# A change to a kernel

A Trainium2 kernel in raw Bass. Each change is traced through the code before it is run; then its result is given, and at the end why.

## The inputs

From the reference program:

~~~python
kernel_name = 'mk_flamingo_gated_d1_seqx_r8_f01f62'
~~~

The reference program's inputs, by name, type and shape:

~~~text
x: float32 [4, 256, 256]
fside_BxS2xS2_0: float32 [4, 256, 256]
ctx_1024: float32 [4, 256, 128]
g_xattn: float32 [1]
g_ffn: float32 [1]
L0_ffn_expert_wealth: float32 [8]
L0_ffn_conf_W: float32 [8, 256]
L0_ffn_conf_b: float32 [8]
L0_ffn_base_gate: float32 [256, 896]
L0_ffn_base_up: float32 [256, 896]
L0_ffn_base_down: float32 [896, 256]
L0_ffn_gate_A: float32 [8, 256, 64]
L0_ffn_gate_B: float32 [8, 64, 896]
L0_ffn_up_A: float32 [8, 256, 64]
L0_ffn_up_B: float32 [8, 64, 896]
L0_ffn_down_A: float32 [8, 896, 64]
L0_ffn_down_B: float32 [8, 64, 256]
~~~

## The kernel

This version passes the check below. Parts that the changes do not touch are left out, as marked.

~~~python
from contextlib import ExitStack
import concourse.bass as bass
from concourse import mybir
ALU = mybir.AluOpType
ACT = mybir.ActivationFunctionType
F32 = mybir.dt.float32
F32R = mybir.dt.float32r
I32 = mybir.dt.int32
U32 = mybir.dt.uint32
BF16 = mybir.dt.bfloat16
AX_X = mybir.AxisListType.X
P = 128
EPS = 1e-6
LN_EPS = 1e-5
QMAX = 127.0
ROUND = 1.5 * 2.0 ** 23
BIG = 3.0e38
GE = 1
def pair_tiles(pairs, groups):
    return (pairs + groups * (P - 1)) // P
def products_of(m):
    def split_product(outs, hi, lo, whi, wlo, first, last):
        n = len(outs)
        for i in range(n):
            m.matmul(outs[i], hi, whi[i], start=first, stop=False, skip_group_check=True)
        for i in range(n):
            m.matmul(outs[i], hi, wlo[i], start=False, stop=False, skip_group_check=True)
        for i in range(n):
            ins = m.matmul(outs[i], lo, whi[i], start=False, stop=last, skip_group_check=True)
        return ins
    return split_product
def build(nc, x, fside, ctxw, g_xattn, g_ffn, wealth, conf_W, conf_b,
          base_gate, base_up, base_down, gate_A, gate_B, up_A, up_B, down_A, down_B, xn, gun, yg, out):
    NB, S, H = x.shape
    I2 = ctxw.shape[2]
    E, _, R = gate_A.shape
    I = base_gate.shape[1]
    ER = E * R
    SCALING = 16.0 / 64.0
    TB = S // P
    NT = NB * TB
    HC, EC, IC = H // P, ER // P, I // P
    IH = I // 2
    K = 2
    NG = K * NT
    PAIRS = NG * P
    G = E // GE
    GR = GE * R
    PT = pair_tiles(PAIRS, G)
# ... lines 50 to 52 left out
    xa_rows = nc.dram_tensor("projected", [NB * S * E, P], F32, kind="Internal").ap()
    stack = ExitStack()
    with stack:
        def sem(name):
            return stack.enter_context(nc.semaphore(name))
        def sb(name, shape, dt=F32, scope=stack):
            return scope.enter_context(nc.sbuf_tensor(name, shape, dt))
        def ps(name, shape, dt=F32, scope=stack):
            return scope.enter_context(nc.psum_tensor(name, shape, dt))
# ... lines 62 to 68 left out
        RING, RW = 4, 512
# ... lines 70 to 83 left out
        with part1:
            def s1(name, shape, dt=F32):
                return sb(name, shape, dt, part1)
# ... lines 87 to 154 left out
            with quant:
# ... lines 156 to 159 left out
                early = ExitStack()
                with early:
                    confT = sb("confT", [E, NB, S], F32, early)
                atrow = sb("atrow", [P, NG, P], BF16, quant)
        part2 = ExitStack()
        with part2:
            def s2(name, shape, dt=F32):
                return sb(name, shape, dt, part2)
            xin = s2("xin", [P, 2, P])
            xz_hi = s2("xz_hi", [P, 2, P], F32R)
            zT, xaT_hi = xz_hi[:, 0, :], xz_hi[:, 1, :]
            xaT_lo = s2("xaT_lo", [P, P], F32R)
            WBe_hi = s2("WBe_hi", [P, I], F32R)
            WBe_lo = s2("WBe_lo", [P, I], F32R)
            gb = s2("gb", [P, I])
            hbuf = s2("hbuf", [P, I])
            hT_hi = s2("hT_hi", [P, IC, P], F32R)
            hT_lo = s2("hT_lo", [P, IC, P], F32R)
            zb = s2("zb", [P, 2, R])
            yb = s2("yb", [P, H])
            WdB_hi = s2("WdB_hi", [P, E, H], F32R)
            WdB_lo = s2("WdB_lo", [P, E, H], F32R)
            bin_ = s2("bin", [P, 2, 2, I])
        base_scope.close()
        wd_scope = ExitStack()
        with wd_scope:
            Wd_hi = sb("Wd_hi", [P, IC, H + GR], F32R, wd_scope)
            Wd_lo = sb("Wd_lo", [P, IC, H + GR], F32R, wd_scope)
        part3 = ExitStack()
        with part3:
            yr = sb("yr", [P, K, NT, H], F32, part3)
        psum = ExitStack()
        with psum:
            A = [ps(f"bank{i}", [P, 512], F32, psum) for i in range(8)]
        X2 = [A[3], A[4], A[5], A[7]]
        psum = ExitStack()
        with psum:
            Ab = [ps(f"bankb{i}", [P, 1024], BF16, psum) for i in range(8)]
        psum = ExitStack()
# ... lines 199 to 201 left out
            pT = ps("pT", [P, 2, 512], F32, psum)
# ... lines 203 to 232 left out
        d_xin, d_y = [sem("d_xin0"), sem("d_xin1")], sem("d_y")
        d_bin = [sem("d_bin0"), sem("d_bin1")]
        s_gadd, s_uadd = sem("s_gadd"), sem("s_uadd")
        s_xzT, s_xzhi, s_xalo, s_WBe = sem("s_xzT"), sem("s_xzhi"), sem("s_xalo"), sem("s_WBe")
        s_exp, s_silu, s_h = sem("s_exp"), sem("s_silu"), sem("s_h")
        s_hT, s_hhi, s_hlo = sem("s_hT"), sem("s_hhi"), sem("s_hlo")
        s_Wd = sem("s_Wd")
        s_down, s_zc, s_zlo, s_y, s_yc = sem("s_down"), sem("s_zc"), sem("s_zlo"), sem("s_y"), sem("s_yc")
# ... lines 241 to 244 left out
        def view(n):
            return raw[:, n % RING, :]
        def add(moves, hi, lo, width):
            chunks.append((moves, hi, lo, width))
        def add_rows(source, hi, lo):
            for i in range(2):
                cols = slice(i * IH, (i + 1) * IH)
                add([(view(len(chunks))[:, 0:IH], source[:, cols])], hi[:, cols], lo[:, cols], IH)
# ... lines 253 to 260 left out
        CH_A = len(chunks)
# ... lines 262 to 266 left out
        CH_B = len(chunks)
# ... lines 268 to 270 left out
        CH_1 = len(chunks)
        for c0 in range(0, IC, 2):
            c1 = min(c0 + 2, IC)
            w = (c1 - c0) * H
            add([(view(len(chunks))[:, 0:w].rearrange("p (c h) -> p c h", h=H),
                  base_down[c0 * P:c1 * P, :].rearrange("(c p) h -> p c h", p=P))],
                Wd_hi[:, c0:c1, 0:H], Wd_lo[:, c0:c1, 0:H], w)
        CH_2 = len(chunks)
        for e in range(0, E, 2):
            to = view(len(chunks)).rearrange("p (e h) -> p e h", e=2)
            src = down_B[e:e + 2].rearrange("e r h -> r e h")
            add([(to[0:R], src), (to[R:P], src)], WdB_hi[:, e:e + 2, :], WdB_lo[:, e:e + 2, :], 2 * H)
        NCH = len(chunks)
        landed = []
        for n in range(NCH):
            landed.append((landed[n - RING] if n >= RING else 0) + 16 * len(chunks[n][0]))
        ITEMS = 3 * NT
        def item(n):
            return (n // 2, n % 2) if n < 2 * NT else (n - 2 * NT, 2)
        pZ, pX = pT[:, 1, 0:P], pT[:, 1, P:2 * P]
        def results(b, k):
            g0 = (k * NT + TB * b) * P
            return yg[g0:g0 + TB * P, :].rearrange("(t p) h -> p t h", p=P)
        def factors_bank(b, w):
            return A[4] if b == 0 and w == 1 else A[b]
        block = stack.enter_context(nc.Block())
        @block.sync
        def _(sp):
            xv = x.rearrange("b (j p) h -> p (b j) h", p=P)
            for b in range(NB):
                sp.dma_start(xs_all[:, 2 * b:2 * b + 2, :], xv[:, 2 * b:2 * b + 2, :]).then_inc(d_x[b], 16)
            for n, (moves, _, _, _) in enumerate(chunks):
                if n >= RING:
                    sp.wait_ge(s_wlo, n - RING + 1)
                for dst, src in moves:
                    sp.dma_start(dst, src).then_inc(d_raw[n % RING], 16)
            sp.wait_ge(d_y, 16 * PT)
            for b in range(NB):
                for k in range(K):
# ... lines 310 to 316 left out
        def _(pool):
# ... lines 318 to 339 left out
            def split_lo(n):
                _, hi, lo, width = chunks[n]
                src = raw[:, n % RING, 0:width]
                if n >= CH_1:
                    src = src.rearrange("p (c h) -> p c h", h=H)
                pool.wait_ge(s_whi, n + 1)
                g.tensor_tensor(lo, src, hi, ALU.subtract).then_inc(s_wlo, 1)
            lo_done = [0]
            def lo(count):
                for _ in range(count):
                    split_lo(lo_done[0])
                    lo_done[0] += 1
            def spread(n, factors):
                return (diag[:, 0:n, :], ident[:, :].unsqueeze(1).to_broadcast([P, n, P]), factors.unsqueeze(2).to_broadcast([P, n, P]),
                        ALU.mult)
# ... lines 355 to 393 left out
            def gather(j):
                if j >= 2:
                    pool.wait_ge(s_xzT, j - 1)
                g.indirect_dma_start(out=xin[:, j % 2, :], out_offset=None, in_=xa_rows,
                                     in_offset=bass.IndirectOffsetOnAxis(ap=xrow[:, j:j + 1], axis=0)).then_inc(d_xin[j % 2], 16)
            def gather_base(j):
                if j >= 2:
                    pool.wait_ge(s_gadd, j - 1)
                    pool.wait_ge(s_uadd, j - 1)
                g.indirect_dma_start(out=bin_[:, j % 2].rearrange("p a i -> p (a i)"), out_offset=None, in_=gun,
                                     in_offset=bass.IndirectOffsetOnAxis(ap=tok[:, j:j + 1], axis=0)).then_inc(d_bin[j % 2], 16)
            def scatter(j):
                pool.wait_ge(s_yc, j + 1)
                g.indirect_dma_start(out=yg, out_offset=bass.IndirectOffsetOnAxis(ap=dest[:, j:j + 1], axis=0),
                                     in_=yb[:, :], in_offset=None).then_inc(d_y, 16)
            pool.wait_ge(s_plan, 1)
            pool.wait_ge(s_share, 3)
            pool.wait_ge(s_made, ITEMS)
            for i in range(3):
                pool.wait_ge(d_bn[i], 16 * ITEMS // 3)
            for j in range(2):
                gather(j)
                gather_base(j)
            lo(NCH - CH_2)
            for j in range(2, PT + 3):
                if j < PT:
                    gather(j)
                    gather_base(j)
                if j >= 3:
                    scatter(j - 3)
            for b in range(0, NB, 2):
                pool.wait_ge(s_out1, TB * (b + 1))
                pool.wait_ge(s_second, b // 2 + 1)
                bt = slice(TB * b, TB * (b + 1))
                g.tensor_tensor(xs_all[:, bt, :], xs_all[:, bt, :], yr[:, 1, bt, :], ALU.add).then_inc(s_sum[b], 1)
        @block.scalar
        def _(act):
            a = nc.scalar
            wv = fside.rearrange("b (j p) h -> p b j h", p=P)
# ... lines 433 to 441 left out
            a.dma_start(gin[:, 1:2], g_ffn.rearrange("(a e) -> a e", a=1).to_broadcast([P, 1])).then_inc(d_small, 16)
            def split(count, end=CH_1):
                for _ in range(count):
                    if done[0] >= end:
                        break
                    n = done[0]
                    _, hi, _, width = chunks[n]
                    src = raw[:, n % RING, 0:width]
                    if n >= CH_1:
                        src = src.rearrange("p (c h) -> p c h", h=H)
                    act.wait_ge(d_raw[n % RING], landed[n])
                    a.copy(hi, src).then_inc(s_whi, 1)
                    done[0] += 1
            done = [0]
# ... lines 456 to 461 left out
            def integers(b, clip, read, made, to, frm):
                act.wait_ge(clip, b + 1)
                if b >= 2:
                    act.wait_ge(read, b - 1)
                a.activation(to, frm, ACT.Identity, bias=rounder[:, 1:2]).then_inc(made, 1)
            def row_copy(b, made, used, copied):
                act.wait_ge(made, b + 1)
                if b >= 2:
                    act.wait_ge(used, b - 1)
                a.copy(wrow[:, b % 2, :], A[6 + b % 2][:, 0:S]).then_inc(copied, 1)
            act.wait_ge(s_rounder, 2)
            a.activation(warm[:, :], ones[:, 0:1], ACT.Silu).then_inc(s_warm, 1)
# ... lines 474 to 496 left out
            for step in range(NB + 2):
# ... lines 498 to 506 left out
                if 0 <= b < NB:
                    act.wait_ge(s_q2Tp, b + 1)
                    if b >= 2:
                        act.wait_ge(s_mm2, b - 1)
                    a.copy(q2T[:, b % 2], Ab[b % 2][:, 0:2 * S].rearrange("p (a s) -> p a s", a=2)).then_inc(s_q2T, 1)
                    row_copy(b, s_cbc, s_deq2, s_crow)
                    if b < 2:
                        split(2)
            def x2_hi(b):
                act.wait_ge(s_x2Tp, b + 1)
                a.copy(x2T_hi[:, b].rearrange("p c s -> p (c s)"), X2[b][:, :]).then_inc(s_x2hi, 1)
            act.wait_ge(s_q2i, NB)
            for b in range(NB):
# ... lines 520 to 539 left out
            def base_out(t):
                item_out(2 * t)
                item_out(2 * t + 1)
            x2_hi(NB - 1)
            base_out(0)
            for b in range(NB):
                act.wait_ge(s_confT, b + 1)
                a.copy(confT[:, b, :], A[6 - b % 2][0:E, 0:S]).then_inc(s_confTc, 1)
            act.wait_ge(s_logit, 1)
            a.activation(bids[:, :, :], bids[:, :, :], ACT.Sigmoid).then_inc(s_sig, 1)
            split(2)
            base_out(1)
            split(2)
            base_out(2)
            act.wait_ge(s_dif, 1)
            a.activation(share[:, 0, :], dif[:, :], ACT.Sigmoid).then_inc(s_share, 1)
            a.activation(share[:, 1, :], dif[:, :], ACT.Sigmoid, scale=-1.0).then_inc(s_share, 1)
            for t in range(3, NT):
                split(3)
                base_out(t)
            split(CH_1)
            for t in range(NT):
                item_out(2 * NT + t)
                if t < CH_2 - CH_1:
                    split(1, CH_2)
            a.activation(warm[:, :], gates[:, 0:1], ACT.Silu).then_inc(s_warm, 1)
            act.wait_ge(s_plan, 1)
            act.wait_ge(s_share, 3)
            act.wait_ge(s_made, ITEMS)
            for i in range(3):
                act.wait_ge(d_bn[i], 16 * ITEMS // 3)
            def xz_hi_copy(j, z=True, xa=True):
                act.wait_ge(s_xzT, j + 3)
                if xa and not (isinstance(j, int) and j == -2):
                    act.wait_ge(s_exp, j + 2)
                if z and not (isinstance(j, int) and j == 1):
                    act.wait_ge(s_y, j - 1)
                part = slice(0 if z else P, 2 * P if xa else P)
                a.copy(xz_hi[:, :, :].rearrange("p a q -> p (a q)")[:, part], pT[:, 1, part]).then_inc(s_xzhi, 1)
            def expert(j):
                src = gid[0:1, j:j + 1] if isinstance(j, int) else gid[0:1, bass.ds(j, 1)]
                return act.value_load(src, min_val=0, max_val=E - 1)
            def stage_B(j, i, e):
                if isinstance(j, int) and j == 0:
                    act.wait_ge(s_wlo, CH_B)
                else:
                    act.wait_ge(s_exp, j)
                to, w = ((WBe_hi, WB_hi), (WBe_lo, WB_lo))[i]
                a.copy(to[:, :], w[:, bass.ds(e, 1), :].rearrange("p a i -> p (a i)")).then_inc(s_WBe, 1)
            def stage_dA(j, i, e):
                if isinstance(j, int) and j == 0:
                    act.wait_ge(s_wlo, CH_2)
                else:
                    act.wait_ge(s_down, j)
                to, w = ((Wd_hi, WdA_hi), (Wd_lo, WdA_lo))[i]
                a.copy(to[:, :, H:H + GR], w[:, :, bass.ds(e, 1), :].rearrange("p c a r -> p c (a r)")).then_inc(s_Wd, 1)
            def silu(j):
                act.wait_ge(s_gadd, j + 1)
                a.activation(gb[:, :], gb[:, :], ACT.Silu).then_inc(s_silu, 1)
            def h_hi(j, half, first=False):
                act.wait_ge(s_hT, 2 * j + half + 1)
                if not first:
                    act.wait_ge(s_down, j)
                lo_, hi_ = ((0, 4), (4, IC))[half]
                a.copy(hT_hi[:, lo_:hi_, :].rearrange("p c q -> p (c q)"), pT[:, half, 0:(hi_ - lo_) * P]).then_inc(s_hhi, 1)
            def tile(j, first=False, ahead=2):
                h_hi(j, 0, first)
                h_hi(j, 1, first)
                e = expert(j + 2) if ahead == 2 else None
                if ahead == 2:
                    stage_B(j + 2, 0, e)
                if ahead >= 1:
                    silu(j + 1)
                xz_hi_copy(j, not first, ahead == 2)
                if ahead == 2:
                    stage_B(j + 2, 1, e)
                if ahead >= 1:
                    e = expert(j + 1)
                    stage_dA(j + 1, 0, e)
                    stage_dA(j + 1, 1, e)
            e = expert(0)
            stage_B(0, 0, e)
            stage_B(0, 1, e)
            xz_hi_copy(-2, z=False)
            stage_dA(0, 0, e)
            stage_dA(0, 1, e)
            split(NCH - CH_2, NCH)
            e = expert(1)
            stage_B(1, 0, e)
            silu(0)
            xz_hi_copy(-1, z=False)
            stage_B(1, 1, e)
            tile(0, first=True)
            tile(1)
            with act.Fori(2, PT - 2) as j:
                tile(j)
            tile(PT - 2, ahead=1)
            tile(PT - 1, ahead=0)
            xz_hi_copy(PT, xa=False)
            for b in range(0, NB, 2):
                act.wait_ge(d_rows[b][1], 16)
                for t in range(TB * b, TB * (b + 1)):
                    ins = a.activation(yr[:, 1, t, :], yr[:, 1, t, :], ACT.Copy, scale=share[:, 1, t:t + 1])
                ins.then_inc(s_second, 1)
        @block.vector
        def _(dve):
            v = nc.vector
            chains = [0]
            s_chain = sem("s_chain")
            def link(ins):
                ins.then_inc(s_chain, 1)
                chains[0] += 1
                dve.wait_ge(s_chain, chains[0])
# ... lines 653 to 658 left out
            link(ins)
            v.tensor_scalar(mv[:, :, 1], mv[:, :, 1], LN_EPS, None, ALU.add).then_inc(s_var, 1)
            for b in range(NB):
                dve.wait_ge(s_wT, b + 1)
                v.tensor_reduce(amx[:, 1, b, :], A[4 + b][:, :].rearrange("p (c s) -> p c s", c=HC), AX_X, ALU.max,
                                apply_absolute_value=True).then_inc(s_wamax, 1)
            dve.wait_ge(s_std, 1)
            v.reciprocal(rstd[:, :], rstd[:, :]).then_inc(s_rstd, 1)
            dve.wait_ge(s_rstd, 1)
            for t in range(NT):
                v.tensor_scalar(q1[:, t % TB, t // TB, :], xs_all[:, t, :], mv[:, t, 0:1], rstd[:, t:t + 1],
                                ALU.subtract, ALU.mult).then_inc(s_xn, 1)
            for b in range(NB):
                dve.wait_ge(s_xT1, b + 1)
                v.tensor_reduce(amx[:, 0, b, :], A[b][:, :].rearrange("p (c s) -> p c s", c=HC), AX_X, ALU.max,
                                apply_absolute_value=True).then_inc(s_xamax, 1)
            dve.wait_ge(s_xamax, NB)
            dve.wait_ge(s_wamax, NB)
            v.tensor_scalar(amx[:, :, :, :], amx[:, :, :, :], EPS, None, ALU.max).then_inc(s_srs, 1)
            dve.wait_ge(s_srs, 1)
            v.reciprocal(tmp8[:, :, :], amx[:, 1]).then_inc(s_srs, 1)
            dve.wait_ge(s_srs, 2)
            v.tensor_tensor(tmp8[:, :, :], amx[:, 0], tmp8[:, :, :], ALU.mult).then_inc(s_ratio, 1)
            for b in range(NB):
                dve.wait_ge(s_cT, b // 2 + 1)
                v.tensor_reduce(amx2[:, 1, b:b + 1], A[6 + b // 2][:, (b % 2) * S:(b % 2 + 1) * S], AX_X, ALU.max,
                                apply_absolute_value=True).then_inc(s_camax, 1)
            dve.wait_ge(s_sq, 1)
            v.tensor_scalar(s_rs[:, 1], s_rs[:, 1], EPS, None, ALU.max).then_inc(s_srs, 1)
            dve.wait_ge(s_srs, 3)
            v.reciprocal(s_rs[:, 0], s_rs[:, 1]).then_inc(s_srs, 1)
            dve.wait_ge(s_srs, 4)
            def smooth(b):
                dve.wait_ge(s_xn, NT)
                dve.wait_ge(d_w[b], 16)
                for w in range(2):
                    dve.wait_ge(s_bc, 2 * b + 1 + w if b == 0 else 2 * b + 2)
                    qv = q1[:, 2 * w:2 * w + 2, b, :]
                    v.tensor_tensor(qv, qv, factors_bank(b, w)[:, w * H:(w + 1) * H].unsqueeze(1).to_broadcast([P, 2, H]), ALU.mult).then_inc(s_smooth, 1)
                dve.wait_ge(s_smooth, 2 * b + 2)
                v.tensor_reduce(am1[:, b, :], q1[:, :, b, :], AX_X, ALU.max, apply_absolute_value=True).then_inc(s_am1, 1)
                dve.wait_ge(s_am1, b + 1)
                scales(am1[:, b, :], inv1[:, b, :], sc1[:, b, :], s_inv1, b)
            def scales(am, inv, sc, s_inv, b):
                link(v.tensor_scalar(am, am, EPS, None, ALU.max))
                v.tensor_scalar(sc, am, 1.0 / QMAX, None, ALU.mult)
                link(v.reciprocal(inv, am))
                v.tensor_scalar(inv, inv, QMAX, None, ALU.mult).then_inc(s_inv, 1)
            def clip1(b):
                dve.wait_ge(s_scaled, 4 * b + 4)
                qf = q1[:, :, b, :]
                v.tensor_scalar(qf, qf, ROUND + QMAX, ROUND - QMAX, ALU.min, ALU.max).then_inc(s_clip, 1)
            def q1T_copy(b):
                dve.wait_ge(s_q1Tp, b + 1)
                if b >= 2:
                    dve.wait_ge(s_mm1, b - 1)
                v.tensor_copy(q1T[:, b % 2].rearrange("p a c s -> p (a c s)"), Ab[b % 2][:, :]).then_inc(s_q1T, 1)
            def deq1(b):
                dve.wait_ge(s_mm1, b + 1)
                dve.wait_ge(s_wrow, b + 1)
                if b >= 2:
                    dve.wait_ge(s_a, b - 1)
                for j in range(TB):
                    ins = v.scalar_tensor_tensor(out=hq[:, b % 2, j, :], in0=A[4 + b % 2][:, j * S:(j + 1) * S],
                                                 scalar=sc1[:, b, j:j + 1], in1=wrow[:, b % 2, :], op0=ALU.mult, op1=ALU.mult)
                ins.then_inc(s_deq1, 1)
# ... lines 725 to 744 left out
            def smooth2(b):
                dve.wait_ge(s_bc2, b + 1)
                dve.wait_ge(d_c, 16 * NB)
                link(v.tensor_tensor(q2[:, b].rearrange("p (w j) q -> p w j q", w=2), q2[:, b].rearrange("p (w j) q -> p w j q", w=2),
                                     A[b][:, 0:2 * I2].rearrange("p (w q) -> p w q", w=2).unsqueeze(2).to_broadcast([P, 2, 2, I2]),
                                     ALU.mult))
                link(v.tensor_reduce(am2[:, b, :], q2[:, b], AX_X, ALU.max, apply_absolute_value=True))
                scales(am2[:, b, :], inv2[:, b, :], sc2[:, b, :], s_inv2, b)
                dve.wait_ge(s_inv2, b + 1)
                v.tensor_scalar(sc2g[:, b, :], sc2[:, b, 0:2], gates[:, 0:1], None, ALU.mult).then_inc(s_sc2g, 1)
            dve.wait_ge(s_a, NB)
            dve.wait_ge(s_gate, 1)
            def clip2(b):
                dve.wait_ge(s_scaled2, 4 * b + 4)
                qf = q2[:, b].rearrange("p i h -> p (i h)")
                v.tensor_scalar(qf, qf, ROUND + QMAX, ROUND - QMAX, ALU.min, ALU.max).then_inc(s_clip2, 1)
            def x1_norm(b):
                dve.wait_ge(s_std2, b + 1)
                rs = rstd2[:, TB * b:TB * (b + 1)]
                link(v.reciprocal(rs, rs))
                for t in range(TB * b, TB * (b + 1)):
                    v.tensor_scalar(q1[:, t % TB, t // TB, :], xs_all[:, t, :], mv2[:, t, 0:1], rstd2[:, t:t + 1],
                                    ALU.subtract, ALU.mult).then_inc(s_x2, 1)
            def x2_lo(b):
                dve.wait_ge(s_x2hi, b + 1)
                v.tensor_tensor(x2T_lo[:, b].rearrange("p c s -> p (c s)"), X2[b][:, :],
                                x2T_hi[:, b].rearrange("p c s -> p (c s)"), ALU.subtract).then_inc(s_x2lo, 1)
            def x1_rows(b):
                dve.wait_ge(s_mm2, b + 1)
# ... lines 774 to 789 left out
                vs = mv2[:, TB * b:TB * (b + 1), 1]
                v.tensor_scalar(vs, vs, LN_EPS, None, ALU.add).then_inc(s_var2, 1)
            for step in range(NB + 5):
                if step < NB:
# ... lines 794 to 800 left out
                if step == 5:
                    dve.wait_ge(s_cWTp, 1)
                    pc = A[2][:, 0:HC * E].rearrange("p (c e) -> p c e", c=HC)
                    link(v.tensor_copy(cWT_hi[:, :, :], pc))
                    v.tensor_tensor(cWT_lo[:, :, :], pc, cWT_hi[:, :, :], ALU.subtract).then_inc(s_cWT, 1)
                if 0 <= step - 5:
                    x2_lo(step - 5)
            def row(r):
                return rows[:, r, :].unsqueeze(1).to_broadcast([P, NT, E])
            def per_tile(ap):
                return ap.unsqueeze(2).to_broadcast([P, NT, E])
# ... lines 812 to 818 left out
            for k in range(K):
# ... lines 820 to 827 left out
                else:
                    v.tensor_tensor(dif[:, :], best[:, 0, :], best[:, 1, :], ALU.subtract).then_inc(s_dif, 1)
            pick_ = pick[:, :, :, :].rearrange("p k t e -> p (k t) e")
            v.tensor_copy(pickb[:, :, :], pick_).then_inc(s_pickb, 1)
# ... lines 832 to 837 left out
            CNT = NG * G
            def floor_of(out_, in_, plus):
                link(v.tensor_scalar(out_, in_, 1.0 / P, plus - 0.5 + 0.5 / P, ALU.mult, ALU.add))
                link(v.tensor_scalar(out_, out_, ROUND, ROUND, ALU.add, ALU.subtract))
# ... lines 842 to 875 left out
            dve.wait_ge(s_share, 2)
            v.tensor_scalar(share[:, :, :], share[:, :, :], gates[:, 1:2], None, ALU.mult).then_inc(s_share, 1)
            dve.wait_ge(s_plan, 1)
            dve.wait_ge(s_share, 3)
            for i in range(3):
                dve.wait_ge(d_bn[i], 16 * ITEMS // 3)
            def xa_lo(j):
                dve.wait_ge(s_xzhi, j + 1)
                v.tensor_tensor(xaT_lo[:, :], pX, xaT_hi[:, :], ALU.subtract).then_inc(s_xalo, 1)
            def halves(ap):
                return ap.rearrange("p (a i) -> p a i", a=2)
            def g_add(j, slot):
                dve.wait_ge(s_exp, j + 1)
                dve.wait_ge(d_bin[slot], 8 * j + (16, 8)[slot])
                if not (isinstance(j, int) and j == 0):
                    dve.wait_ge(s_h, j)
                v.tensor_tensor(halves(gb[:, :]), pG[:, :, 0:IH], halves(bin_[:, slot, 0, :]), ALU.add).then_inc(s_gadd, 1)
            def u_add(j, slot):
                if not (isinstance(j, int) and j == 0):
                    dve.wait_ge(s_hT, 2 * j)
                v.tensor_tensor(halves(hbuf[:, :]), pU[:, :, 0:IH], halves(bin_[:, slot, 1, :]), ALU.add).then_inc(s_uadd, 1)
            def h_mul(j):
                dve.wait_ge(s_silu, j + 1)
                dve.wait_ge(s_uadd, j + 1)
                v.tensor_tensor(hbuf[:, :], hbuf[:, :], gb[:, :], ALU.mult).then_inc(s_h, 1)
            def h_lo(j, half):
                dve.wait_ge(s_hhi, 2 * j + half + 1)
                lo_, hi_ = ((0, 4), (4, IC))[half]
                v.tensor_tensor(hT_lo[:, lo_:hi_, :].rearrange("p c q -> p (c q)"), pT[:, half, 0:(hi_ - lo_) * P],
                                hT_hi[:, lo_:hi_, :].rearrange("p c q -> p (c q)"), ALU.subtract).then_inc(s_hlo, 1)
            def z_copy(j, par, first=False):
                dve.wait_ge(s_down, j + 1)
                if not first:
                    dve.wait_ge(s_xzT, j + 3)
                v.tensor_scalar(zb[:, :, :], pY[par][:, H:H + GR].unsqueeze(1).to_broadcast([P, 2, R]), SCALING, None,
                                ALU.mult).then_inc(s_zc, 1)
            def z_lo(j):
                dve.wait_ge(s_xzhi, j + 4)
                v.tensor_tensor(zT[R:P, :], pZ[R:P, :], zT[R:P, :], ALU.subtract).then_inc(s_zlo, 1)
            def y_copy(j, par, first=False):
                dve.wait_ge(s_y, j + 1)
                if not first:
                    dve.wait_ge(d_y, 16 * j)
                v.tensor_copy(yb[:, :], pY[par][:, 0:H]).then_inc(s_yc, 1)
            def tile(j, par, first=False, second=False, ahead=2):
                if not first:
                    z_copy(j - 1, 1 - par, second)
                h_lo(j, 0)
                h_lo(j, 1)
                if ahead >= 1:
                    g_add(j + 1, 1 - par)
                    u_add(j + 1, 1 - par)
                if not first:
                    z_lo(j - 1)
                if ahead == 2:
                    xa_lo(j + 2)
                if ahead >= 1:
                    h_mul(j + 1)
                if not first:
                    y_copy(j - 1, 1 - par, second)
            xa_lo(0)
            g_add(0, 0)
            u_add(0, 0)
            xa_lo(1)
            h_mul(0)
            tile(0, 0, first=True)
            tile(1, 1, second=True)
            with dve.Fori(2, PT - 3, 2) as j:
                tile(j, 0)
                tile(j + 1, 1)
            tile(PT - 3, 0)
            tile(PT - 2, 1, ahead=1)
            tile(PT - 1, 0, ahead=0)
            z_copy(PT - 1, 0)
            z_lo(PT - 1)
            y_copy(PT - 1, 0)
            for b in range(NB):
                dve.wait_ge(d_rows[b][0], 16)
                for t in range(TB * b, TB * (b + 1)):
                    v.scalar_tensor_tensor(out=xs_all[:, t, :], in0=yr[:, 0, t, :], scalar=share[:, 0, t:t + 1],
                                           in1=xs_all[:, t, :], op0=ALU.mult, op1=ALU.add).then_inc(s_out1, 1)
                if b % 2:
                    dve.wait_ge(d_rows[b][1], 16)
                    for t in range(TB * b, TB * (b + 1)):
                        dve.wait_ge(s_out1, t + 1)
# ... lines 961 to 964 left out
        def _(pe):
# ... lines 966 to 989 left out
            for b in range(NB):
                for w in range(2):
                    pe.wait_ge(s_diag, 2 * b + w + 1)
                    m.matmul(factors_bank(b, w)[:, w * H:(w + 1) * H], ones[:, :], diag[:, 2 * w:2 * w + 2, :].rearrange("p a q -> p (a q)"),
                             start=True, stop=True).then_inc(s_bc, 1)
            pe.wait_ge(s_camax, NB)
            def products1(b):
                pe.wait_ge(s_q1T, b + 1)
                if b >= 2:
                    pe.wait_ge(s_deq1, b - 1)
                for j in range(TB):
                    for c in range(HC):
                        ins = m.matmul(A[4 + b % 2][:, j * S:(j + 1) * S], q1T[:, b % 2, 0, c, j * P:(j + 1) * P],
                                       q1T[:, b % 2, 1, c, :], start=(c == 0), stop=(c == HC - 1))
                ins.then_inc(s_mm1, 1)
            for b in range(NB):
# ... lines 1006 to 1017 left out
                if b >= 2:
                    pe.wait_ge(s_wrow, b - 1)
                m.matmul(A[6 + b % 2][:, 0:S], ones[:, :], diag[:, 0:2, :].rearrange("p a q -> p (a q)"), start=True, stop=True).then_inc(s_wbc, 1)
            products1(NB - 1)
            pe.wait_ge(s_wrow, NB)
# ... lines 1023 to 1028 left out
            for b in range(NB):
                pe.wait_ge(s_diag2, b + 1)
                m.matmul(A[b][:, 0:2 * I2], ones[:, :], diag[:, 0:2, :].rearrange("p a q -> p (a q)"), start=True, stop=True).then_inc(s_bc2, 1)
            def products2(b):
                pe.wait_ge(s_q2T, b + 1)
                if b >= 2:
                    pe.wait_ge(s_deq2, b - 1)
                for j in range(TB):
                    ins = m.matmul(A[4 + b % 2][:, j * H:(j + 1) * H], q2T[:, b % 2, 0, j * P:(j + 1) * P], q2T[:, b % 2, 1, :],
                                   start=True, stop=True)
                ins.then_inc(s_mm2, 1)
            for b in range(NB):
# ... lines 1041 to 1049 left out
                if b >= 2:
                    pe.wait_ge(s_crow, b - 1)
                m.matmul(A[6 + b % 2][:, 0:S], ones[:, :], diag[:, 0:2, :].rearrange("p a q -> p (a q)"), start=True, stop=True).then_inc(s_cbc, 1)
            products2(NB - 1)
            pe.wait_ge(d_small, 80)
# ... lines 1055 to 1059 left out
            def logits(b):
                if b >= 2:
                    pe.wait_ge(s_confTc, b - 1)
                else:
                    pe.wait_ge(s_cWT, 1)
                for c in range(HC):
                    ins = split_product([A[6 - b % 2][0:E, 0:S]], cWT_hi[:, c, :], cWT_lo[:, c, :],
                                        [x2T_hi[:, b, c, :]], [x2T_lo[:, b, c, :]], c == 0, c == HC - 1)
                ins.then_inc(s_confT, 1)
            def x2_T(b):
                if b == 3:
                    pe.wait_ge(s_crow, NB)
                elif b >= 1:
                    pe.wait_ge(s_deq2, NB - 2 + b)
                pe.wait_ge(s_x2, TB * (b + 1))
                for c in range(HC):
                    for j in range(TB):
                        ins = m.transpose(X2[b][:, c * S + j * P:c * S + (j + 1) * P], q1[:, j, b, c * P:(c + 1) * P], ident[:, :])
                ins.then_inc(s_x2Tp, 1)
# ... lines 1079 to 1099 left out
            def base(t):
                products(2 * t)
                products(2 * t + 1)
# ... lines 1103 to 1108 left out
            for b in range(NB):
                pe.wait_ge(s_x2lo, max(b + 1, 3) if b % 2 else b + 1)
                logits(b)
            pe.wait_ge(s_confTc, NB)
# ... lines 1113 to 1120 left out
            CNT = NG * G
# ... lines 1122 to 1141 left out
            pe.wait_ge(s_plan, 1)
            def expert(j):
                src = gid[0:1, j:j + 1] if isinstance(j, int) else gid[0:1, bass.ds(j, 1)]
                return pe.value_load(src, min_val=0, max_val=E - 1)
            def xa_T(j, par):
                pe.wait_ge(d_xin[par], 8 * j + (16, 8)[par])
                return m.transpose(pX, xin[:, par, :], ident[:, :])
            def expand(j):
                pe.wait_ge(s_xalo, j + 1)
                pe.wait_ge(s_WBe, 2 * (j + 1))
                if not (isinstance(j, int) and j == 0):
                    pe.wait_ge(s_gadd, j)
                    pe.wait_ge(s_uadd, j)
                for i in range(2):
                    cols = slice(i * IH, (i + 1) * IH)
                    for k, (x_, w_) in enumerate(((xaT_hi, WBe_hi), (xaT_hi, WBe_lo), (xaT_lo, WBe_hi))):
                        m.matmul(pG[:, i, 0:IH], x_[0:R, :], w_[0:R, cols], start=(k == 0), stop=(k == 2))
                        ins = m.matmul(pU[:, i, 0:IH], x_[R:P, :], w_[R:P, cols], start=(k == 0), stop=(k == 2))
                ins.then_inc(s_exp, 1)
            def h_T(j, last=False):
                pe.wait_ge(s_h, j + 1)
                if not (isinstance(j, int) and j == 0):
                    pe.wait_ge(s_hlo, 2 * j)
                for half, chunks_ in enumerate((range(0, 4), range(4, IC))):
                    if half and not last:
                        pe.wait_ge(s_xalo, j + 2)
                    if half and not (isinstance(j, int) and j < 2):
                        pe.wait_ge(s_zlo, j - 1)
                    for c in chunks_:
                        ins = m.transpose(pT[:, half, (c % 4) * P:(c % 4 + 1) * P], hbuf[:, c * P:(c + 1) * P], ident[:, :])
                    ins.then_inc(s_hT, 1)
            def down_products(j, par, chunks_):
                if chunks_[0] == 0:
                    pe.wait_ge(s_Wd, 2 * (j + 1))
                    if not (isinstance(j, int) and j < 2):
                        pe.wait_ge(s_yc, j - 1)
                for c in chunks_:
                    if c in (0, 4):
                        pe.wait_ge(s_hlo, 2 * j + 1 + c // 4)
                    ins = split_product([pY[par][:, 0:H + GR]], hT_hi[:, c, :], hT_lo[:, c, :],
                                        [Wd_hi[:, c, :]], [Wd_lo[:, c, :]], c == 0, c == IC - 1)
                if c == IC - 1:
                    ins.then_inc(s_down, 1)
            def z_T(j):
                pe.wait_ge(s_zc, j + 1)
                return m.transpose(pZ, zb[:, :, :].rearrange("p a r -> p (a r)"), ident[:, :])
            def down_B_products(j, par, e):
                pe.wait_ge(s_zlo, j + 1)
                if isinstance(j, int) and j == 0:
                    pe.wait_ge(s_wlo, NCH)
                for i, w in enumerate((WdB_hi, WdB_lo)):
                    ins = m.matmul(pY[par][:, 0:H], zT[:, :], w[:, bass.ds(e, 1), :].rearrange("p a w -> p (a w)"),
                                   start=False, stop=(i == 1), skip_group_check=True)
                ins.then_inc(s_y, 1)
            def tile(j, par, first=False, ahead=2):
                h_T(j, ahead == 0)
                if ahead >= 1:
                    expand(j + 1)
                down_products(j, par, range(0, 4))
                pe.wait_ge(s_hlo, 2 * j + 2)
                if not first:
                    ins = z_T(j - 1)
                if ahead == 2:
                    ins = xa_T(j + 2, par)
                ins.then_inc(s_xzT, 1)
                down_products(j, par, range(4, IC))
                if not first:
                    down_B_products(j - 1, 1 - par, expert(j - 1))
            xa_T(0, 0).then_inc(s_xzT, 1)
            expand(0)
            xa_T(1, 1).then_inc(s_xzT, 1)
            tile(0, 0, first=True)
            tile(1, 1)
            with pe.Fori(2, PT - 3, 2) as j:
                tile(j, 0)
                tile(j + 1, 1)
            tile(PT - 3, 0)
            tile(PT - 2, 1, ahead=1)
            tile(PT - 1, 0, ahead=0)
            z_T(PT - 1).then_inc(s_xzT, 1)
            down_B_products(PT - 1, 0, expert(PT - 1))
_INS = ['x', 'fside_BxS2xS2_0', 'ctx_1024', 'g_xattn', 'g_ffn', 'L0_ffn_expert_wealth', 'L0_ffn_conf_W', 'L0_ffn_conf_b',
        'L0_ffn_base_gate', 'L0_ffn_base_up', 'L0_ffn_base_down', 'L0_ffn_gate_A', 'L0_ffn_gate_B', 'L0_ffn_up_A',
        'L0_ffn_up_B', 'L0_ffn_down_A', 'L0_ffn_down_B']
def kernel(**inputs):
    import numpy as _np
    import concourse.bacc as _bacc
    from concourse import mybir as _mybir
    from concourse.bass_utils import run_bass_kernel_spmd as _run
    nc = _bacc.Bacc("TRN2", target_bir_lowering=False, num_devices=1)
    arrays, args = {}, []
    for name in _INS:
        a = _np.ascontiguousarray(inputs[name])
        arrays[f"in_{name}_dram"] = a
        args.append(nc.dram_tensor(f"in_{name}_dram", a.shape, _mybir.dt.from_np(a.dtype), kind="ExternalInput").ap())
# ... lines 1237 to 1239 left out
    for name, rows, cols in (("normed", tokens, shape[2]), ("base_products", tokens, 2 * inputs['L0_ffn_base_gate'].shape[1]),
                             ("results", pairs + 128 * tiles, shape[2])):
        args.append(nc.dram_tensor(name, [rows, cols], _mybir.dt.float32, kind="Internal").ap())
    args.append(nc.dram_tensor("out_0_dram", shape, _mybir.dt.from_np(_np.dtype('float32')), kind="ExternalOutput").ap())
# ... lines 1244 to 1247 left out
~~~

## The check

Each version is built for the chip and then run in the instruction-level simulator with its race detector on. The run must end, and the outputs must be finite and agree with the reference within bounds. A version can fail by a data race, a semaphore race, a deadlock, NaN or inf, wrong values, a read of memory that it has not written, or a refusal by the build. The simulator fills memory that was never written with NaN and refuses most reads of bytes that still belong to an earlier tile. The race detector takes semaphore waits and drains, with what follows from them, as order. Queue order serves between TensorE's matmuls and transposes, except in the row-tile case below; on another engine it does not order a compute instruction's write after an earlier compute instruction's read, whatever the distance. It also counts as data races, when nothing orders them, two engines on one PSUM bank and 32-partition quadrant, reads included; two matmuls from different row tiles of one tiling mode into one bank and quadrant; and two Pool instructions in which different Q7 cores both read or both write the same 16 partitions, the cores being counted from each operand's start partition. A wait on an engine's compute instruction covers its earlier compute instructions. Most reads of SBUF or PSUM bytes last written under another tensor's name are refused, padding included.

## Change 1, to the kernel above

~~~diff
--- before.py
+++ after.py
@@ -173,8 +173,8 @@
             WBe_lo = s2("WBe_lo", [P, I], F32R)
             gb = s2("gb", [P, I])
             hbuf = s2("hbuf", [P, I])
-            hT_hi = s2("hT_hi", [P, IC, P], F32R)
-            hT_lo = s2("hT_lo", [P, IC, P], F32R)
+            hT_hi = s2("hT_hi", [P, 2, IC, P], F32R)
+            hT_lo = s2("hT_lo", [P, 2, IC, P], F32R)
             zb = s2("zb", [P, 2, R])
             yb = s2("yb", [P, H])
             WdB_hi = s2("WdB_hi", [P, E, H], F32R)
@@ -287,6 +287,12 @@
         ITEMS = 3 * NT
         def item(n):
             return (n // 2, n % 2) if n < 2 * NT else (n - 2 * NT, 2)
+        FIRST, LAST = 4, PT - 3
+        def has(j, ahead):
+            return not isinstance(j, int) or 0 <= j + ahead < PT
+        def wait(engine, s, count):
+            if not isinstance(count, int) or count > 0:
+                engine.wait_ge(s, count)
         pZ, pX = pT[:, 1, 0:P], pT[:, 1, P:2 * P]
         def results(b, k):
             g0 = (k * NT + TB * b) * P
@@ -415,12 +421,12 @@
                 gather(j)
                 gather_base(j)
             lo(NCH - CH_2)
-            for j in range(2, PT + 3):
+            for j in range(2, PT + 4):
                 if j < PT:
                     gather(j)
                     gather_base(j)
-                if j >= 3:
-                    scatter(j - 3)
+                if j >= 4:
+                    scatter(j - 4)
             for b in range(0, NB, 2):
                 pool.wait_ge(s_out1, TB * (b + 1))
                 pool.wait_ge(s_second, b // 2 + 1)
@@ -568,12 +574,13 @@
             act.wait_ge(s_made, ITEMS)
             for i in range(3):
                 act.wait_ge(d_bn[i], 16 * ITEMS // 3)
-            def xz_hi_copy(j, z=True, xa=True):
+            def xz_hi_copy(j):
                 act.wait_ge(s_xzT, j + 3)
-                if xa and not (isinstance(j, int) and j == -2):
-                    act.wait_ge(s_exp, j + 2)
-                if z and not (isinstance(j, int) and j == 1):
-                    act.wait_ge(s_y, j - 1)
+                z, xa = has(j, -2), has(j, 2)
+                if xa:
+                    wait(act, s_exp, j + 2)
+                if z:
+                    wait(act, s_y, j - 2)
                 part = slice(0 if z else P, 2 * P if xa else P)
                 a.copy(xz_hi[:, :, :].rearrange("p a q -> p (a q)")[:, part], pT[:, 1, part]).then_inc(s_xzhi, 1)
             def expert(j):
@@ -596,46 +603,46 @@
             def silu(j):
                 act.wait_ge(s_gadd, j + 1)
                 a.activation(gb[:, :], gb[:, :], ACT.Silu).then_inc(s_silu, 1)
-            def h_hi(j, half, first=False):
+            def h_hi(j, par, half):
                 act.wait_ge(s_hT, 2 * j + half + 1)
-                if not first:
-                    act.wait_ge(s_down, j)
+                wait(act, s_down, j - 1)
                 lo_, hi_ = ((0, 4), (4, IC))[half]
-                a.copy(hT_hi[:, lo_:hi_, :].rearrange("p c q -> p (c q)"), pT[:, half, 0:(hi_ - lo_) * P]).then_inc(s_hhi, 1)
-            def tile(j, first=False, ahead=2):
-                h_hi(j, 0, first)
-                h_hi(j, 1, first)
-                e = expert(j + 2) if ahead == 2 else None
-                if ahead == 2:
+                a.copy(hT_hi[:, par, lo_:hi_, :].rearrange("p c q -> p (c q)"), pT[:, half, 0:(hi_ - lo_) * P]).then_inc(s_hhi, 1)
+            def tile(j, par):
+                if has(j, 0):
+                    h_hi(j, par, 0)
+                    h_hi(j, par, 1)
+                if has(j, -1):
+                    stage_dA(j - 1, 1, expert(j - 1))
+                if has(j, 2):
+                    e = expert(j + 2)
                     stage_B(j + 2, 0, e)
-                if ahead >= 1:
+                if has(j, 1):
                     silu(j + 1)
-                xz_hi_copy(j, not first, ahead == 2)
-                if ahead == 2:
+                if has(j, 2) or has(j, -2):
+                    xz_hi_copy(j)
+                if has(j, 2):
                     stage_B(j + 2, 1, e)
-                if ahead >= 1:
-                    e = expert(j + 1)
-                    stage_dA(j + 1, 0, e)
-                    stage_dA(j + 1, 1, e)
+                if has(j, 0):
+                    stage_dA(j, 0, expert(j))
             e = expert(0)
             stage_B(0, 0, e)
             stage_B(0, 1, e)
-            xz_hi_copy(-2, z=False)
-            stage_dA(0, 0, e)
-            stage_dA(0, 1, e)
-            split(NCH - CH_2, NCH)
+            xz_hi_copy(-2)
             e = expert(1)
             stage_B(1, 0, e)
             silu(0)
-            xz_hi_copy(-1, z=False)
+            xz_hi_copy(-1)
             stage_B(1, 1, e)
-            tile(0, first=True)
-            tile(1)
-            with act.Fori(2, PT - 2) as j:
-                tile(j)
-            tile(PT - 2, ahead=1)
-            tile(PT - 1, ahead=0)
-            xz_hi_copy(PT, xa=False)
+            tile(0, 0)
+            split(NCH - CH_2, NCH)
+            for j in range(1, FIRST):
+                tile(j, j % 2)
+            with act.Fori(FIRST, LAST, 2) as j:
+                tile(j, 0)
+                tile(j + 1, 1)
+            for j in range(LAST, PT + 2):
+                tile(j, j % 2)
             for b in range(0, NB, 2):
                 act.wait_ge(d_rows[b][1], 16)
                 for t in range(TB * b, TB * (b + 1)):
@@ -898,57 +905,51 @@
                 dve.wait_ge(s_silu, j + 1)
                 dve.wait_ge(s_uadd, j + 1)
                 v.tensor_tensor(hbuf[:, :], hbuf[:, :], gb[:, :], ALU.mult).then_inc(s_h, 1)
-            def h_lo(j, half):
+            def h_lo(j, par, half):
                 dve.wait_ge(s_hhi, 2 * j + half + 1)
                 lo_, hi_ = ((0, 4), (4, IC))[half]
-                v.tensor_tensor(hT_lo[:, lo_:hi_, :].rearrange("p c q -> p (c q)"), pT[:, half, 0:(hi_ - lo_) * P],
-                                hT_hi[:, lo_:hi_, :].rearrange("p c q -> p (c q)"), ALU.subtract).then_inc(s_hlo, 1)
-            def z_copy(j, par, first=False):
+                v.tensor_tensor(hT_lo[:, par, lo_:hi_, :].rearrange("p c q -> p (c q)"), pT[:, half, 0:(hi_ - lo_) * P],
+                                hT_hi[:, par, lo_:hi_, :].rearrange("p c q -> p (c q)"), ALU.subtract).then_inc(s_hlo, 1)
+            def z_copy(j, par):
                 dve.wait_ge(s_down, j + 1)
-                if not first:
-                    dve.wait_ge(s_xzT, j + 3)
+                wait(dve, s_xzT, j + 4 if has(j, -1) else 0)
                 v.tensor_scalar(zb[:, :, :], pY[par][:, H:H + GR].unsqueeze(1).to_broadcast([P, 2, R]), SCALING, None,
                                 ALU.mult).then_inc(s_zc, 1)
             def z_lo(j):
-                dve.wait_ge(s_xzhi, j + 4)
+                dve.wait_ge(s_xzhi, j + 5)
                 v.tensor_tensor(zT[R:P, :], pZ[R:P, :], zT[R:P, :], ALU.subtract).then_inc(s_zlo, 1)
-            def y_copy(j, par, first=False):
+            def y_copy(j, par):
                 dve.wait_ge(s_y, j + 1)
-                if not first:
-                    dve.wait_ge(d_y, 16 * j)
+                wait(dve, d_y, 16 * j)
                 v.tensor_copy(yb[:, :], pY[par][:, 0:H]).then_inc(s_yc, 1)
-            def tile(j, par, first=False, second=False, ahead=2):
-                if not first:
-                    z_copy(j - 1, 1 - par, second)
-                h_lo(j, 0)
-                h_lo(j, 1)
-                if ahead >= 1:
+            def tile(j, par):
+                if has(j, -2):
+                    z_copy(j - 2, par)
+                if has(j, -3):
+                    y_copy(j - 3, 1 - par)
+                if has(j, 0):
+                    h_lo(j, par, 0)
+                    h_lo(j, par, 1)
+                if has(j, 1):
                     g_add(j + 1, 1 - par)
                     u_add(j + 1, 1 - par)
-                if not first:
-                    z_lo(j - 1)
-                if ahead == 2:
+                    h_mul(j + 1)
+                if has(j, -2):
+                    z_lo(j - 2)
+                if has(j, 2):
                     xa_lo(j + 2)
-                if ahead >= 1:
-                    h_mul(j + 1)
-                if not first:
-                    y_copy(j - 1, 1 - par, second)
             xa_lo(0)
             g_add(0, 0)
             u_add(0, 0)
             xa_lo(1)
             h_mul(0)
-            tile(0, 0, first=True)
-            tile(1, 1, second=True)
-            with dve.Fori(2, PT - 3, 2) as j:
+            for j in range(FIRST):
+                tile(j, j % 2)
+            with dve.Fori(FIRST, LAST, 2) as j:
                 tile(j, 0)
                 tile(j + 1, 1)
-            tile(PT - 3, 0)
-            tile(PT - 2, 1, ahead=1)
-            tile(PT - 1, 0, ahead=0)
-            z_copy(PT - 1, 0)
-            z_lo(PT - 1)
-            y_copy(PT - 1, 0)
+            for j in range(LAST, PT + 3):
+                tile(j, j % 2)
             for b in range(NB):
                 dve.wait_ge(d_rows[b][0], 16)
                 for t in range(TB * b, TB * (b + 1)):
@@ -1158,27 +1159,26 @@
                         m.matmul(pG[:, i, 0:IH], x_[0:R, :], w_[0:R, cols], start=(k == 0), stop=(k == 2))
                         ins = m.matmul(pU[:, i, 0:IH], x_[R:P, :], w_[R:P, cols], start=(k == 0), stop=(k == 2))
                 ins.then_inc(s_exp, 1)
-            def h_T(j, last=False):
+            def h_T(j):
                 pe.wait_ge(s_h, j + 1)
                 if not (isinstance(j, int) and j == 0):
                     pe.wait_ge(s_hlo, 2 * j)
                 for half, chunks_ in enumerate((range(0, 4), range(4, IC))):
-                    if half and not last:
+                    if half and has(j, 1):
                         pe.wait_ge(s_xalo, j + 2)
-                    if half and not (isinstance(j, int) and j < 2):
-                        pe.wait_ge(s_zlo, j - 1)
+                    if half:
+                        wait(pe, s_zlo, j - 2)
                     for c in chunks_:
                         ins = m.transpose(pT[:, half, (c % 4) * P:(c % 4 + 1) * P], hbuf[:, c * P:(c + 1) * P], ident[:, :])
                     ins.then_inc(s_hT, 1)
             def down_products(j, par, chunks_):
                 if chunks_[0] == 0:
                     pe.wait_ge(s_Wd, 2 * (j + 1))
-                    if not (isinstance(j, int) and j < 2):
-                        pe.wait_ge(s_yc, j - 1)
+                    wait(pe, s_yc, j - 1)
                 for c in chunks_:
                     if c in (0, 4):
                         pe.wait_ge(s_hlo, 2 * j + 1 + c // 4)
-                    ins = split_product([pY[par][:, 0:H + GR]], hT_hi[:, c, :], hT_lo[:, c, :],
+                    ins = split_product([pY[par][:, 0:H + GR]], hT_hi[:, par, c, :], hT_lo[:, par, c, :],
                                         [Wd_hi[:, c, :]], [Wd_lo[:, c, :]], c == 0, c == IC - 1)
                 if c == IC - 1:
                     ins.then_inc(s_down, 1)
@@ -1193,33 +1193,36 @@
                     ins = m.matmul(pY[par][:, 0:H], zT[:, :], w[:, bass.ds(e, 1), :].rearrange("p a w -> p (a w)"),
                                    start=False, stop=(i == 1), skip_group_check=True)
                 ins.then_inc(s_y, 1)
-            def tile(j, par, first=False, ahead=2):
-                h_T(j, ahead == 0)
-                if ahead >= 1:
+            def tile(j, par):
+                if has(j, 0):
+                    h_T(j)
+                if has(j, 1):
                     expand(j + 1)
-                down_products(j, par, range(0, 4))
-                pe.wait_ge(s_hlo, 2 * j + 2)
-                if not first:
-                    ins = z_T(j - 1)
-                if ahead == 2:
+                if has(j, -1):
+                    down_products(j - 1, 1 - par, range(0, 4))
+                ins = None
+                if has(j, 0):
+                    pe.wait_ge(s_hlo, 2 * j + 2)
+                if has(j, -2):
+                    ins = z_T(j - 2)
+                if has(j, 2):
                     ins = xa_T(j + 2, par)
-                ins.then_inc(s_xzT, 1)
-                down_products(j, par, range(4, IC))
-                if not first:
-                    down_B_products(j - 1, 1 - par, expert(j - 1))
+                if ins is not None:
+                    ins.then_inc(s_xzT, 1)
+                if has(j, -1):
+                    down_products(j - 1, 1 - par, range(4, IC))
+                if has(j, -2):
+                    down_B_products(j - 2, par, expert(j - 2))
             xa_T(0, 0).then_inc(s_xzT, 1)
             expand(0)
             xa_T(1, 1).then_inc(s_xzT, 1)
-            tile(0, 0, first=True)
-            tile(1, 1)
-            with pe.Fori(2, PT - 3, 2) as j:
+            for j in range(FIRST):
+                tile(j, j % 2)
+            with pe.Fori(FIRST, LAST, 2) as j:
                 tile(j, 0)
                 tile(j + 1, 1)
-            tile(PT - 3, 0)
-            tile(PT - 2, 1, ahead=1)
-            tile(PT - 1, 0, ahead=0)
-            z_T(PT - 1).then_inc(s_xzT, 1)
-            down_B_products(PT - 1, 0, expert(PT - 1))
+            for j in range(LAST, PT + 2):
+                tile(j, j % 2)
 _INS = ['x', 'fside_BxS2xS2_0', 'ctx_1024', 'g_xattn', 'g_ffn', 'L0_ffn_expert_wealth', 'L0_ffn_conf_W', 'L0_ffn_conf_b',
         'L0_ffn_base_gate', 'L0_ffn_base_up', 'L0_ffn_base_down', 'L0_ffn_gate_A', 'L0_ffn_gate_B', 'L0_ffn_up_A',
         'L0_ffn_up_B', 'L0_ffn_down_A', 'L0_ffn_down_B']
~~~

### Trace

1. The hunks in order.
 - `hT_hi` and `hT_lo` become `[P, 2, IC, P]`, with two slots by `par`.
 - `FIRST, LAST = 4, PT - 3`, `has` and `wait` are new helpers.
 - Pool: the loop runs to `PT + 4`, and the scatter lags by 4 on `yb`, `d_y`.
 - ACT: `xz_hi_copy` uses `has` and waits `s_y` at `j - 2`. `h_hi` writes slot `par` and waits `s_down` at `j - 1`. `stage_dA` is split over two tiles. `split(NCH - CH_2, NCH)` moves behind `tile(0, 0)`. The loops are re-cut.
 - DVE: `h_lo` takes a slot, `z_copy` and `z_lo` lag by 2, `y_copy` lags by 3, and `h_mul` moves earlier.
 - PE: the down products lag by 1, while `z_T` and `down_B_products` lag by 2. `pT`, `pY`, `s_xzT`, `s_down`, `s_y` are involved.

2. Shapes. `X2[b]` is 512 wide and holds `HC * S`, and `xv[:, 2 * b:2 * b + 2]` gives TB = 2, so S = 256, HC = 2 and H = 256. The added bytes are 2 * IC * 128 * 4 per partition, which is 7168 at IC = 7. The total cannot be formed from the printed lines, and this growth is modest against 224 KiB. The base code's `Fori(2, PT - 3, 2)` followed by `tile(PT - 3, 0)` needs PT - 3 even, so `Fori(4, PT - 3, 2)` with slots 0, 1 keeps the parities.

3. hT slots. Does `h_hi(j)` overwrite a slot still being read? Slot `par` last held tile j-2, which is read by `down_products(j-2)`. `wait(act, s_down, j - 1)` counts products 0..j-2. At j = 4 it waits for 3, the products of tile 2. DVE's `h_lo` follows through `s_hhi`. The slots are safe.

4. pY. PE tile j writes `pY[1 - par]` for tile j-1, whose earlier tenant was j-3. `wait(pe, s_yc, j - 1)` with argument j-1 asks for j-2, which is copies 0..j-3. `z_copy(j-2)` reads after `s_down` j-1, and `down_B_products(j-2)` waits `s_zlo` j-1, behind that read. No write meets a read.

5. pT bank 1. Tile j's z and xa transposes come after `pe.wait_ge(s_hlo, 2 * j + 2)`. For j = PT that wait is gone. Could `z_T(PT-2)` land on `pZ` before `z_lo(PT-3)` has read it? `z_T` waits `s_zc` PT-1, the copy at the head of DVE tile PT, and `z_lo(PT-3)` is earlier on DVE. A wait on an engine's compute instruction covers its earlier compute instructions, so this is ordered. `h_T(j)` half 1 waits `s_xalo` j+2 and `s_zlo` j-2, which are the readers of tile j-1.

6. Counts of `s_xzT`. There are two increments before tile 0, then one per tile, so tile j raises it to j+3, through tile PT+1. `xz_hi_copy(j)` waits j+3 and raises `s_xzhi` to j+3. `z_lo(j-2)` waits (j-2)+5 = j+3, and `xa_lo(j+2)` waits j+3. For zT reuse, `s_y` j-2 means `down_B_products(j-3)` is done. For xaT reuse, `s_exp` j+2 covers `expand(j+1)`. These agree.

7. Split `stage_dA`. `stage_dA(j, 0)` in tile j waits `s_down` j, given by PE tile j. `stage_dA(j, 1)` sits in ACT tile j+1 behind `h_hi(j+1)`, whose transposes PE issues first in tile j+1. `down_products(j)` then waits `s_Wd` 2(j+1). There is no cycle in the steady state.

8. `yb`. `y_copy(j-3)` waits `d_y` 16(j-3), from scatters 0..j-4. Pool issues `scatter(j-4)` in iteration j, behind `gather(j)` (`s_xzT` j-1) and `gather_base(j)` (`s_gadd`, `s_uadd` j-1). DVE reaches that count in tile j-3. In the steady state this advances.

9. The moved `split(NCH - CH_2, NCH)`. Before the change it ran ahead of `silu(0)` and of tile 0. Now ACT issues `tile(0, 0)` first. Does anything in ACT's tile 0 need the WdB chunks to be split? ACT's tile 0 holds `xz_hi_copy(0)`, since `has(0, 2)` is true, and it waits `s_xzT` ≥ 3.
 - The first two increments come from `xa_T(0, 0)` and `xa_T(1, 1)`. The third is at PE tile 0, on `ins = xa_T(j + 2, par)`, which is `xa_T(2, 0)`.
 - `pe.wait_ge(d_xin[par], 8 * j + (16, 8)[par])` gives 8*2 + 16 = 32 on `d_xin[0]`.
 - `gather(0)` supplies 16, and only `gather(2)` supplies the next 16.

10. Pool's order is `gather(0)`, `gather_base(0)`, `gather(1)`, `gather_base(1)`, `lo(NCH - CH_2)`, and only then the loop that begins with `gather(2)`. Each `split_lo(n)` has `pool.wait_ge(s_whi, n + 1)`. Which n remain? `stage_dA(0, ...)` of the passing code waits `s_wlo` CH_2 before the later splits, and PE waits `s_wlo` NCH, so this last call covers n = CH_2..NCH-1. It needs `s_whi` up to NCH.

11. Could ACT have raised `s_whi` past CH_2 earlier? `split(CH_1)` stops at `end=CH_1`, and the item loop calls `split(1, CH_2)`, which stops at CH_2. The only call with end NCH is the moved one, now behind `tile(0, 0)`. NCH - CH_2 counts the WdB chunks from `range(0, E, 2)`, so it is at least one. `item_out` and `products` are left out, but the passing code relied on the same call to reach NCH, and in the printed lines `s_whi` is raised only in `split`.

12. The cycle closes. ACT waits at `xz_hi_copy(0)` for `s_xzT` 3. PE waits at `xa_T(2, 0)` for `d_xin[0]` 32 while it stands at 16. Pool waits in `split_lo(CH_2)` for `s_whi` CH_2+1. The increment for that stands behind ACT's blocked instruction. The Trainium skill's architecture page describes one instruction stream per engine, synchronized only by semaphores, so ACT cannot take the split early. Prefetched DMA into `raw` does not help, because `s_whi` comes only from the copy. No data timing changes this.

13. Remaining place: the old sequence, for contrast. There the split waited only on `d_raw` and stood ahead of `xz_hi_copy(-1)`, whose xa needs only `gather(1)`. Pool could finish `lo` and reach `gather(2)` before ACT asked for `s_xzT` 3. The move alone creates the cycle.

14. Weighing. The slots, banks and lagged counts hold in the lines traced. The circular wait ACT → PE → Pool → ACT in tile 0 is certain on every schedule and comes before any steady-state tile. A refusal for space is possible but unsupported. The forecast is a deadlock.

Verdict before the run: it deadlocks (chance of passing: 3 in 100).

### Result

The version deadlocked.

~~~text
DeadlockException: Deadlock detected!
simulate(): machine quiescent with 14 timeline(s) still parked — deadlock:
  Core 0: PE waits for PL, PL waits for ACT, ACT waits for PE.
  The program has branches, so an instruction said to be still to come may never run.
  Core 0: PE is stuck at I-3141 (Matmult, kernel.py:1149): d_xin0 (Sem204) is 16 and must be >= 32. PL I-373 (DMACopy, kernel.py:403) would add 16, but comes 5 instructions after I-363, where PL is stuck; 10 more instructions would add to it.
  Core 0: PL is stuck at I-363 (TensorTensor, kernel.py:352): s_whi (Sem118) is 39 and must be 
~~~

## Trying a fix

Steps 10 to 12 found it: PE's `d_xin0` 16 against 32 is `xa_T(2, 0)`, and PL's `s_whi` 39, its threshold cut off, is `split_lo`. The repair must issue `gather(2)` before that `lo`; doing so on Pool keeps ACT's split late, as intended.

~~~diff
--- before.py
+++ after.py
@@ -421,9 +421,10 @@
                 gather(j)
                 gather_base(j)
-            lo(NCH - CH_2)
             for j in range(2, PT + 4):
                 if j < PT:
                     gather(j)
                     gather_base(j)
+                if j == 2:
+                    lo(NCH - CH_2)
                 if j >= 4:
                     scatter(j - 4)
~~~

`gather(2)` needs only `s_xzT` 1, and `gather_base(2)` only `s_gadd` and `s_uadd` 1; all come before ACT's tile 0. That tile can then end, and the late split feeds Pool's `lo` before `gather(3)`. PE first needs `s_wlo` NCH in tile 2. The slots keep their waits. The remaining risk is a second fault in the lagged pipeline or in left-out allocation lines, which the early stop would have hidden. Chance of passing: 88 in 100.

The patched version passed the check.

The run confirms that issuing `gather(2)` ahead of `lo` breaks the ring, and that the late split and the two-tile lag then hold in the simulator; the patched version was not run on a chip. The patch cures the fault and keeps every line of change 1 in force. Pool's last `lo` calls now stand behind the waits of `gather_base(2)`. Those waits are met before ACT's late split begins, because `silu(1)` in ACT's tile 0 waits for `s_gadd` 2, which DVE gives after `u_add(0, 0)`. The "must" of the try holds only while ACT's split stays late: moving that split back ahead of `tile(0, 0)` would break the ring too.

## Why change 1 failed

The deciding rule is that an engine's own stream is in order: a wait that it stands at holds back every later increment it would give. It rests on the code's semaphores and on the architecture page of the Trainium skill, with one instruction stream per engine. Before the change, ACT's split stood ahead of `silu(0)` and `tile(0, first=True)`, so Pool's `lo` could finish first. A chip would hang too (not run), since the cycle does not depend on timing.

The trace in hindsight. The forecast of a deadlock was right. Step 12 decided it, on the facts of steps 9 to 11, and those steps hold.

Step 11 leans on `split` being the only printed source of `s_whi` while parts are left out; the result agrees with it. The patched version settles the open doubts for the simulator: the slots and lagged counts of steps 3 to 8. It keeps the slots and counts unchanged, and in step 8's Pool loop only `lo` was added, at j = 2.

To carry over. When a software pipeline is re-cut and a one-time block of work moves behind its first tile, list what another engine needs from that block before it can issue the input which that tile waits for. Here the prefetch of tile 2 stood behind Pool's share of the moved split.
